# A change to a kernel

A Trainium2 kernel in raw Bass. Each change is traced through the code before it is run; then its result is given, and at the end why.

## The inputs

From the reference program:

~~~python
kernel_name = 'mk_decoder_preln_d1_seqx_r4_2e1123'
~~~

The reference program's inputs, by name, type and shape:

~~~text
x: float32 [32, 112, 256]
ctx_1024: float32 [32, 375, 256]
mask_BxSxS2_ik1: int32 [32, 112, 375]
L0_attn_norm1_w: float32 [256]
L0_attn_Wq: float32 [256, 256]
L0_attn_Wk: float32 [256, 256]
L0_attn_Wv: float32 [256, 256]
L0_attn_beta_w: float32 [256, 1]
L0_attn_beta_b: float32 [1]
L0_attn_Wo: float32 [256, 256]
L0_attn_alpha_logit: float32 [256]
L0_attn_norm2_w: float32 [256]
L0_attn_w_gate: float32 [256, 512]
L0_attn_w_up: float32 [256, 512]
L0_attn_w_down: float32 [512, 256]
L0_xattn_wq: float32 [256, 256]
L0_xattn_wk: float32 [256, 256]
L0_xattn_wv: float32 [256, 256]
L0_xattn_w_out: float32 [256, 256]
L0_ffn_gate_w: float32 [6, 256]
L0_ffn_gate_b: float32 [6]
L0_ffn_ew1: float32 [6, 256, 256]
L0_ffn_ew2: float32 [6, 256, 256]
L0_ffn_ew3: float32 [6, 256, 256]
L0_ffn_fc1: float32 [256, 256]
L0_ffn_fc2: float32 [256, 256]
L0_ffn_fc3: float32 [256, 256]
~~~

## The kernel

This version passes the check below. Parts that the changes do not touch are left out, as marked.

~~~python
from contextlib import ExitStack
import numpy as np
import concourse.bass as bass
from concourse import mybir
ALU = mybir.AluOpType
ACT = mybir.ActivationFunctionType
F32 = mybir.dt.float32
F32R = mybir.dt.float32r
BF16 = mybir.dt.bfloat16
I32 = mybir.dt.int32
AX = mybir.AxisListType.X
P = 128
B, T, D = 32, 112, 256
S2 = 375
HEADS, HD = 16, 16
FF = 512
NE, EW = 6, 256
GB = 4
G = B // GB
GT = GB * T
DC = D // P
FC = FF // P
KC = 3
KP = S2 // KC
S2E = S2 + 1
HPG = DC * (NE + 1)
FRONT = 4
LEVELS = (2, 4, 8, 16, 32, 64)
# ... lines 29 to 35 stand in the diff
DENSE = (3, 7)
HPB = 4
LN_EPS, RMS_EPS = 1e-5, 1e-6
M_SUNEG, M_LE, M_B1, M_BT = 0, 1, 2, 3
N_MASKS = 4 + len(LEVELS)
def shape_constants():
    t = np.arange(T)
    row, col = t[:, None], t[None, :]
    masks = np.zeros((T, N_MASKS, T), np.float32)
    masks[:, M_SUNEG] = np.where(col > row, -1.0, 0.0)
    masks[:, M_LE] = row <= col
# ... lines 47 to 51 left out
    keep = np.ones((P, GT), np.float32)
    keep[:, ::T] = 0.0
    return {"masks": masks, "ident": np.eye(P, dtype=np.float32), "keep": keep}
def decoder_layer(nc, io, out):
    with ExitStack() as ctx:
        def sb_in(scope):
            return lambda name, shape, dt=F32: scope.enter_context(nc.sbuf_tensor(name, shape, dt))
        def sem(name):
            return ctx.enter_context(nc.semaphore(name))
        sb = sb_in(ctx)
        psum = ctx.enter_context(nc.psum_tensor("psum", [P, 8, 512], F32))
        bank = [psum[:, i, :] for i in range(8)]
        x = sb("x_res", [T, B, D])
        ident = sb("ident_sb", [P, P])
# ... lines 66 to 76 left out
        rs = sb("rs", [T, 2, GB])
# ... lines 78 to 118 left out
        with ExitStack() as scope:
            w2 = sb_in(scope)
            for name in ("xk", "xv"):
                wparts[name] = tuple(w2(f"w{name}_{part}", [P, DC, D], F32R) for part in ("hi", "lo"))
            ctxT = w2("ctxT", [P, DC, S2])
            chi = w2("chi", [P, DC, S2E], F32R)
            clo = w2("clo", [P, DC, S2E], F32R)
            maskq = w2("maskq", [T, S2], I32)
            maskk = w2("maskk", [KP, KC, T], I32)
            biasq = w2("biasq", [T, RB, S2])
            flagk = w2("flagk", [KP, RB, KC, T], BF16)
            negbig = w2("negbig", [KP, KP], BF16)
            h2 = w2("h2", [T, D])
            h2T = w2("h2T", [P, DC, T])
            qhi = w2("qhi", [P, DC, T], F32R)
# ... lines 134 to 147 stand in the diff
            rden = w2("rden", [T, HEADS, 1])
            on = w2("on", [T, HEADS, HD])
            onT = w2("onT", [P, DC, T])
        with ExitStack() as scope:
            w3 = sb_in(scope)
            h3 = w3("h3", [T, GB, D])
            h3hi = w3("h3hi", [P, DC, GT], F32R)
            h3lo = w3("h3lo", [P, DC, GT], F32R)
            ehi = [w3("ehi0", [P, NE + 1, DC, EW], F32R)]
            sg3 = w3("sg3", [P, 2, GT])
            rhi = w3("rhi", [P, DC, NE], F32R)
# ... lines 159 to 163 left out
            cmp1 = w3("cmp1", [T, GB, NE, NE])
            rank = w3("rank", [T, GB, NE])
            wsum = w3("wsum", [T, GB, 1])
            gate = w3("gate", [T, GB, NE])
            hid3 = w3("hid3", [P, 2, GT])
            hid3hi = w3("hid3hi", [P, 2, DC, GT], F32R)
            hid3lo = w3("hid3lo", [P, 2, DC, GT], F32R)
        apart = {nc.gpsimd.engine: sem("pool_waited"), nc.vector.engine: sem("dve_waited")}
        names = """x_in0 x_in w_in2 router_in c_in c_in2 masks_in setup_pool setup_act setup_dve alpha_t alpha_d w_hi w_lo
            bn1 var1 rs1 xn1 h1 blog ht_ps ht_hi ht_lo q_ps k_ps v_ps q_sb va_sb v_scan tanh_b ksq kscale_a root_b kscale_b kscale_c kscale
            kt_sb kT_ps vt_ps kT_sb vt_sb gram_ps aq_ps negs cmask tri0a tri0 aT_sb
# ... lines 175 to 188 stand in the diff
            return 4 if isinstance(g, int) and g == 0 else 2
        def max_bank(row, hd):
            return (2, 6)[hd % 2] if is_row(row, 0) else 4 + hd % 2
        def over_rows(mask):
            return masks[:, mask, :].unsqueeze(1).broadcast_to([T, GB, T])
        def wait_apart(eng, semaphore, value):
            eng.wait_ge(semaphore, value)
# ... lines 196 to 203 stand in the diff
                                    ("gate", "L0_attn_w_gate", 1), ("up", "L0_attn_w_up", 1)):
                src = io[arg].rearrange("(c p) n -> p c n", p=P)
                for n in range(src.shape[2] // D):
                    pieces.append((src[:, :, cols(n, D)], [w[:, :, cols(n, D)] for w in wparts[name]], norm))
            src = io["L0_attn_w_down"].rearrange("(c p) n -> p c n", p=P)
            for n in range(FC // DC):
                pieces.append((src[:, cols(n, DC)], [w[:, cols(n, DC)] for w in wparts["down"]], None))
            for name, arg in (("xk", "xwk"), ("xv", "xwv")):
                pieces.append((io[arg].rearrange("(c p) n -> p c n", p=P), [w[:] for w in wparts[name]], None))
            return pieces
        pieces = split_weights()
# ... lines 215 to 221 left out
        def _(sp):
            def load_x(g, done):
                sp.dma_start(x[:, g * GB:(g + 1) * GB, :], io["x"][g * GB:(g + 1) * GB].rearrange("b t d -> t b d")).then_inc(s[done], 16)
            def load_piece(k):
                if k >= STAGES:
                    sp.wait_ge(s["w_lo"], k - STAGES + 1)
                sp.dma_start(stage[:, k % STAGES], pieces[k][0]).then_inc(s[f"stage{k % STAGES}"], 16)
# ... lines 229 to 231 left out
            for tile, name in ((keep, "keep"), (masks, "masks")):
                sp.dma_start(tile[:], io[name]).then_inc(s["masks_in"], 16)
# ... lines 234 to 237 left out
            for tile, name in ((xwq, "xwq"), (xwo, "xwo")):
                sp.dma_start(tile[:], io[name].rearrange("(c p) n -> p c n", p=P)).then_inc(s["w_in2"], 16)
            sp.dma_start(router[:], io["router"].rearrange("(c p) n -> p c n", p=P)).then_inc(s["router_in"], 16)
            def load_expert(k):
                n = PIECES + k
                if n - STAGES < PIECES:
                    sp.wait_ge(s["w_lo"], n - STAGES + 1)
                else:
                    sp.wait_ge(s3["w_lo"], k - STAGES + 1)
                sp.dma_start(stage[:, n % STAGES], io[("e1", "e3", "e2")[k % 3]][k // 3].rearrange("(c p) n -> p c n", p=P)).then_inc(s[f"stage{n % STAGES}"], 16)
            sp.wait_ge(s["vt_ps"], G)
            def load_context(t, par):
                b = t * RB + par
                if not is_row(b, 0):
                    sp.wait_ge(s2["c_lo"], b)
                sp.dma_start(ctxT[:], io["ctxT"][bass.ds(b, 1)].rearrange("a (c p) k -> p (a c) k", p=P)).then_inc(s2["ctx_in"], 16)
            def load_masks(t, par):
                b = t * RB + par
                if not is_row(b, 0):
                    sp.wait_ge(s2["flags"], b)
                ready = s2["mask_in"]
                sp.dma_start(maskq[:], io["mask"][bass.ds(b, 1)].rearrange("a q k -> (a q) k")).then_inc(ready, 16)
# ... lines 260 to 270 stand in the diff
                sp.dma_start(qst[par][ROWS:ROWS + 1].bitcast(F32), negm[:].bitcast(F32)).then_inc(s2["negm_in"], 16)
            def step(t, par, load=True, heads=True):
                if load:
                    load_masks(*ahead(t, par, 3))
                    load_context(*ahead(t, par, 3))
                if heads:
                    spread_heads(*ahead(t, par, 2))
# ... lines 278 to 296 stand in the diff
            with sp.Fori(0, ROUNDS) as t:
                for par in range(RB):
                    step(t, par)
            step(ROUNDS, 0, load=ROUNDS * RB + 3 < B)
            step(ROUNDS, 1, load=ROUNDS * RB + 4 < B)
            step(ROUNDS, 2, load=False)
            step(ROUNDS + 1, 0, load=False, heads=False)
            for k in range(STAGES, 3 * (NE + 1)):
                load_expert(k)
            with sp.Fori(0, G) as g:
                sp.wait_ge(s3["x_new"], (g + 1) * (NE + 1))
                sp.dma_start(out[bass.ds(g * GB, GB)].rearrange("b t d -> t b d"), x[:, bass.ds(g * GB, GB), :]).then_inc(s3["x_out"], 16)
            sp.wait_ge(s3["x_out"], 16 * G)
        @block.gpsimd
        def _(pool):
# ... lines 312 to 318 left out
            def powers(g):
                pool.wait_ge(s["var1"], g + 1)
                nc.gpsimd.tensor_tensor(rs[:], rs[:], half[:, 0:1, :].broadcast_to([T, 2, GB]), op=ALU.pow).then_inc(s["rs1"], 1)
            def key_scale(g):
                wait_apart(pool, s["ksq"], g + 1)
                nc.gpsimd.tensor_scalar(small[:, 2], small[:, 2], 1e-24, None, ALU.max).then_inc(s["kscale_b"], 1)
                pool.wait_ge(s["kscale_b"], g + 1)
                nc.gpsimd.tensor_tensor(small[:, 3], small[:, 2], half[:, 0, :], op=ALU.pow).then_inc(s["kscale_c"], 1)
                pool.wait_ge(s["kscale_c"], g + 1)
                pool.wait_ge(s["root_b"], g + 1)
                nc.gpsimd.tensor_tensor(small[:, 4], small[:, 3], small[:, 1], op=ALU.mult).then_inc(s["kscale"], 1)
# ... lines 330 to 339 stand in the diff
            def step(g, mlp=True, ahead=True):
                pool.wait_ge(s["negs"], g + 1)
                for n in range(len(LEVELS)):
                    nc.gpsimd.tensor_tensor(cT[:, n], negT[:], over_rows(M_BT + 1 + n), op=ALU.mult).then_inc(s["cmask"], 1)
                    if n == 2 and ahead:
                        powers(g + 1)
                if mlp:
                    add_attention(g - 1)
                if ahead:
                    root_beta(g + 1)
                    key_scale(g + 1)
# ... lines 351 to 373 left out
            def mask_bias(t, par):
                b = t * RB + par
                if not isinstance(b, int) or b >= RB:
                    pool.wait_ge(s2["sc_ps"], SLOTS * (b - RB + 1))
                wait_apart(pool, s2["mask_in"], 32 * (b + 1))
                nc.gpsimd.tensor_scalar(biasq[:, par, :], maskq[:], 1.0, -BIG, ALU.is_equal, ALU.mult)
                nc.gpsimd.tensor_scalar(flagk[:, par], maskk[:], 1.0, None, ALU.is_equal).then_inc(s2["flags"], 1)
            def step(t, par, power=True):
                mask_bias(*ahead(t, par, 2))
                if power:
                    rsqrt(*ahead(t, par, 3))
            mask_bias(0, 0)
# ... lines 386 to 391 stand in the diff
            step(0, 0)
            step(0, 1)
            step(0, 2)
            with pool.Fori(1, ROUNDS) as t:
                for par in range(RB):
                    step(t, par)
            for par in range(RB):
                step(ROUNDS, par, power=ROUNDS * RB + par + 3 < B)
            def rsqrt_group(g):
                pool.wait_ge(s3["stat"], g + 1)
# ... lines 402 to 408 stand in the diff
            nc.gpsimd.tensor_tensor(rlo[:], router[:], rhi[:].bitcast(F32), op=ALU.subtract).then_inc(s3["r_lo"], 1)
            for k in range(3 * (NE + 1)):
                n = PIECES + k
                if k == 0:
                    pool.wait_ge(s2["pv_done"], SLOTS * (B - 1) + PROBS)
                if k == 6:
                    pool.wait_ge(s2["x_new"], B)
                pool.wait_ge(s3["w_hi"], k + 1)
                nc.gpsimd.tensor_tensor(elo[k % 3][:, k // 3], stage[:, n % STAGES], ehi[k % 3][:, k // 3].bitcast(F32), op=ALU.subtract).then_inc(s3["w_lo"], 1)
                if k == 3 * FRONT + 2:
                    rsqrt_group(1)
# ... lines 420 to 422 left out
        def _(pe):
            def transpose_in(src, b0, b1, done):
                for c in range(DC):
                    for j in range(GB):
                        mm = pe.transpose(bank[b0 if c == 0 else b1][:, cols(j)], src[:, j, cols(c, P)], ident[0:T, 0:T])
                mm.then_inc(done, 1)
# ... lines 429 to 435 left out
            def weight_cols(name, m):
                return [tuple(w[:, c, cols(m, P)] for w in wparts[name]) for c in range(DC)]
            def token_cols(parts, j, chunks=DC):
                return [tuple(part[:, c, cols(j)] for part in parts) for c in range(chunks)]
# ... lines 440 to 444 left out
            def project_k1(g):
# ... lines 446 to 448 left out
                for j in range(GB):
                    mm = split_products(bank[4 + j // 2][0:T, cols(j % 2, D)], zip(token_cols((hThi, hTlo), j), chunks_of(wparts["k"])))
                mm.then_inc(s["k_ps"], 1)
            def project_q1(g):
                for m in range(DC):
                    mm = split_products(bank[2 + m][:, 0:GT], zip(weight_cols("q", m), chunks_of((hThi, hTlo))))
                mm.then_inc(s["q_ps"], 1)
            def project_v1(g, m):
                split_products(bank[m][:, 0:GT], zip(weight_cols("v", m), chunks_of((hThi, hTlo)))).then_inc(s["v_ps"], 1)
# ... lines 458 to 479 left out
            def mlp_down(p, rows=range(GB)):
                pe.wait_ge(s["hid_lo"], FC * (p + 1))
                for j in rows:
                    mm = split_products(bank[4 + j // 2][0:T, cols(j % 2, D)], zip(token_cols((hidhi, hidlo), j, FC), chunks_of(wparts["down"], FC)))
                if GB - 1 in rows:
                    mm.then_inc(s["down_ps"], 1)
            def transpose_v(g):
# ... lines 487 to 489 left out
                for j in range(GB):
                    for c in range(DC):
                        mm = pe.transpose(bank[4 + j // 2][0:T, (j % 2) * D + c * P:(j % 2) * D + (c + 1) * P], vs[:, c, cols(j)], ident[:])
# ... lines 493 to 497 left out
            def products_of_keys(g):
                pe.wait_ge(s["kT_sb"], g + 1)
                for j in range(GB):
                    for c in range(DC):
                        mm = pe.matmul(bank[4][0:T, cols(j)], kT[:, c, cols(j)], kT[:, c, cols(j)], start=c == 0, stop=c == DC - 1)
                mm.then_inc(s["gram_ps"], 1)
                project_v1(g, 1)
                for j in range(GB):
                    for c in range(DC):
                        mm = pe.matmul(bank[5][0:T, cols(j)], kT[:, c, cols(j)], qT[:, c, cols(j)], start=c == 0, stop=c == DC - 1)
                mm.then_inc(s["aq_ps"], 1)
            def double(g, n, mlp):
                for u in range(2):
# ... lines 511 to 519 left out
                    for j in (2 * u, 2 * u + 1):
                        mm = pe.matmul(bank[6 + u][0:T, cols(j % 2)], cT[:, n, j], tri[:, j], start=True, stop=True)
# ... lines 522 to 524 left out
                for u in range(2):
# ... lines 526 to 529 left out
                    if n < len(LEVELS) - 1:
                        for j in (2 * u, 2 * u + 1):
                            mm = pe.matmul(bank[u][0:T, cols(j % 2)], triT[:, j], xq[:, j], start=True, stop=True)
                        mm.then_inc(s["tps_t"], 1)
                    for j in (2 * u, 2 * u + 1):
                        mm = pe.matmul(bank[2 + u][0:T, cols(j % 2)], xq[:, j], triT[:, j], start=True, stop=True)
                    mm.then_inc(s["tps_tt"], 1)
            def solve_values(g):
                pe.wait_ge(s["triT_up"], 2 * len(LEVELS) * (g + 1))
                for j in range(GB):
                    mm = pe.matmul(bank[j // 2][0:T, cols(j % 2, D)], triT[:, j], vt[:, j], start=True, stop=True)
                mm.then_inc(s["y_ps"], 1)
            def attend(g):
                pe.wait_ge(s["y_sb"], g + 1)
                pe.wait_ge(s["aT_sb"], g + 1)
                for c in range(DC):
                    for j in range(GB):
                        mm = pe.matmul(bank[6 + c][:, cols(j)], y[:, j, cols(c, P)], aT[:, j], start=True, stop=True)
                mm.then_inc(s["oT_ps"], 1)
            def project_o(g):
                pe.wait_ge(s["oT_lo"], g + 1)
                for j in range(GB):
                    mm = split_products(bank[6 + j // 2][0:T, cols(j % 2, D)], zip(token_cols((oThi, oTlo), j), chunks_of(wparts["o"])))
# ... lines 553 to 592 left out
            def project_k(t, par, m):
                f = t * RB + par
                if m == 0:
                    pe.wait_ge(s2["c_lo"], f + 1)
                    if not is_row(f, 0):
                        pe.wait_ge(s2["v_sb"], 2 * f)
                split_products(bank[DENSE[m]][:, 0:S2E], zip(weight_cols("xk", m), chunks_of((chi, clo)))).then_inc(s2["k_ps"], 1)
            def transpose_h(t, par):
                f = t * RB + par
                pe.wait_ge(s2["h"], f + 1)
                pe.wait_ge(s2["k_lo"], DC * (f + 1))
                for c in range(DC):
                    mm = pe.transpose(bank[DENSE[1]][:, cols(c)], h2[:, cols(c, P)], ident[0:T, 0:T])
                mm.then_inc(s2["hT_ps"], 1)
            def project_q(t, par):
                f = t * RB + par
                pe.wait_ge(s2["hT_sb"], f + 1)
                for m in range(DC):
                    for c in range(DC):
                        mm = pe.matmul(bank[DENSE[1]][:, (DC + m) * T:(DC + m + 1) * T], xwq[:, c, cols(m, P)], h2T[:, c], start=c == 0, stop=c == DC - 1)
                mm.then_inc(s2["q_ps"], 1)
            def project_v(t, par, part):
                f = t * RB + par
                if part == 0:
                    pe.wait_ge(s2["q_lo"], f + 1)
                elif isinstance(f, int) and f < 2:
                    pe.wait_ge(s2["k_lo"], DC * f + 1)
                else:
                    pe.wait_ge(s2["x_new"], f - 2)
                for c3 in ((0, 1), (2,))[part]:
                    keys = [(chi[:, c, cols(c3, KP)], clo[:, c, cols(c3, KP)]) for c in range(DC)]
                    mm = split_products(bank[DENSE[1 - part]][0:KP, cols(c3 % 2, D)], zip(keys, chunks_of(wparts["xv"])))
                mm.then_inc(s2[("v01_ps", "v_ps")[part]], 1)
            def row_max(t, par, heads):
# ... lines 627 to 643 stand in the diff
                    pe.wait_ge(s2["negm_in"], 16 * (b + 1))
                    pe.wait_ge(s2["flags"], b + 1)
                pe.wait_ge(s2["exp"], SLOTS * b + q + 1)
# ... lines 647 to 655 stand in the diff
                c3 = q // HPB
                if q == 0 and not is_row(b, 0):
                    pe.wait_ge(s2["pv_sb"], b)
                pe.wait_ge(s2["exp"], SLOTS * b + q + 4)
                for i in range(HPB):
                    hd = HPB * (q % HPB) + i
                    row = 2 * HD * i
                    mm = pe.matmul(bank[6][row:row + 2 * HD, cols(hd // HPB)], vaug[par][:, c3, hd], pr[q % PROBS][:, i],
                                   start=q == 0, stop=c3 == KC - 1, skip_group_check=True)
                mm.then_inc(s2["pv_done"], 1)
            def transpose_o(t, par):
                p = t * RB + par
                pe.wait_ge(s2["pv_sb"], p + 1)
                if isinstance(p, int) and p >= B - 3:
                    pe.wait_ge(s2["v_sb"], 2 * B)
                    pe.wait_ge(s2["x_new"], p)
                else:
                    pe.wait_ge(s2["k_lo"], DC * (p + 3) + 1)
                for g4 in range(HPB):
                    mm = pe.transpose(bank[DENSE[0]][0:T, cols(g4, P)], pv[:, cols(g4)], ident[:])
                mm.then_inc(s2["ot_ps"], 1)
            def transpose_on(t, par):
                p = t * RB + par
                pe.wait_ge(s2["on"], p + 1)
                for c in range(DC):
                    mm = pe.transpose(bank[DENSE[0]][:, cols(c)], on[:].rearrange("q h d -> q (h d)")[:, cols(c, P)], ident[0:T, 0:T])
# ... lines 682 to 684 left out
                pe.wait_ge(s2["onT_sb"], p + 1)
                for c in range(DC):
                    mm = pe.matmul(bank[DENSE[0]][0:T, 0:D], onT[:, c], xwo[:, c], start=c == 0, stop=c == DC - 1)
                mm.then_inc(s2["wo_ps"], 1)
            def step(t, par, first=False, following=2):
                prev, nxt, far = ahead(t, par, -1), ahead(t, par, 1), ahead(t, par, 2)
                for q in range(SLOTS):
                    mask_scores(t, par, q)
                    score(t, par, q, 0)
                    if following >= 1 and q < HEADS // 2:
                        row_max(*nxt, (2 * q,))
# ... lines 696 to 707 stand in the diff
                        transpose_o(*prev)
                    if q == 4 and following >= 2:
                        transpose_h(*far)
                    if q == 5 and not first:
                        transpose_on(*prev)
                    if q == 6 and following >= 2:
                        project_q(*far)
                    if q == 7 and not first:
                        project_out(*prev)
                    if q == 8 and following >= 1:
# ... lines 718 to 723 left out
            def route(g, n):
                j, (hp, rp), c = n // (3 * DC), ((h3hi, rhi), (h3hi, rlo), (h3lo, rhi))[n // DC % 3], n % DC
                mm = pe.matmul(bank[2][0:T, cols(j, NE)], hp[:, c, cols(j)], rp[:, c], start=n % (3 * DC) == 0, stop=n % (3 * DC) == 3 * DC - 1)
                if n == GB * 3 * DC - 1:
                    mm.then_inc(s3["lg_ps"], 1)
            def half_expert(g, e, m, w):
                it = DC * e + m
                b0, done, left = ((4, "g_ps", "silu"), (6, "u_ps", "hid"))[w]
# ... lines 732 to 740 left out
                parts = [(wp[w][:, e, c, cols(m, P)], hp[:, c]) for wp, hp in ((ehi, h3hi), (elo, h3hi), (ehi, h3lo)) for c in range(DC)]
                for n, (wp, hp) in enumerate(parts):
                    mm = pe.matmul(bank[b0 + it % 2][:, 0:GT], wp, hp, start=n == 0, stop=n == len(parts) - 1)
                    if n == len(parts) - 1:
                        mm.then_inc(s3[done], 1)
# ... lines 746 to 751 left out
            def contract(g, e):
# ... lines 753 to 756 left out
                for j in range(GB):
                    parts = [(hp[:, e % 2, c, cols(j)], wp[2][:, e, c]) for hp, wp in ((hid3hi, ehi), (hid3hi, elo), (hid3lo, ehi)) for c in range(DC)]
                    for n, (hp, wp) in enumerate(parts):
                        mm = pe.matmul(bank[down_bank(e) + j // 2][0:T, cols(j % 2, D)], hp, wp, start=n == 0, stop=n == len(parts) - 1)
# ... lines 761 to 796 left out
            project_k(0, 1, 1)
            row_max(0, 0, range(10, 12))
            mlp_down(G - 1, range(0, GB // 2))
            row_max(0, 0, range(12, 14))
            mlp_down(G - 1, range(GB // 2, GB))
            row_max(0, 0, range(14, HEADS))
            transpose_h(0, 1)
            project_q(0, 1)
            pe.wait_ge(s["x_mlp"], G)
            transpose_max(0, 0)
            project_v(0, 1, 0)
# ... lines 808 to 814 stand in the diff
                for par in range(RB):
                    step(t, par)
            for par in range(RB):
                step(ROUNDS, par)
            step(ROUNDS + 1, 0, following=1)
            step(ROUNDS + 1, 1, following=0)
            for q in (SLOTS - 2, SLOTS - 1):
                weighted_values(ROUNDS + 1, 1, q)
            half_expert(0, 0, 0, 0)
            transpose_o(ROUNDS + 1, 1)
            half_expert(0, 0, 1, 0)
            transpose_on(ROUNDS + 1, 1)
            half_expert(0, 0, 0, 1)
            project_out(ROUNDS + 1, 1)
# ... lines 829 to 834 left out
        def _(act):
            act.dma_start(ident[:], io["ident"]).then_inc(s["c_in"], 16)
# ... lines 837 to 852 left out
            def copy_q1(g):
                act.wait_ge(s["q_ps"], g + 1)
# ... lines 855 to 866 left out
            def scale_values(g):
                act.wait_ge(s["vt_ps"], g + 1)
                for j in range(GB):
                    last = nc.scalar.activation(vt[:, j], bank[4 + j // 2][0:T, cols(j % 2, D)], ACT.Copy, scale=small[:, 1, j:j + 1])
# ... lines 871 to 876 left out
            def scale_keys(g):
                act.wait_ge(s["k_ps"], g + 1)
                for j in range(GB):
                    last = nc.scalar.activation(kt[:, j], bank[4 + j // 2][0:T, cols(j % 2, D)], ACT.Square, accum_out=small[:, 2, j:j + 1])
# ... lines 881 to 884 left out
                for j in range(GB):
                    last = nc.scalar.activation(kt[:, j], bank[4 + j // 2][0:T, cols(j % 2, D)], ACT.Copy, scale=small[:, 4, j:j + 1])
                last.then_inc(s["kt_sb"], 1)
            def high_context(t, par):
                f = t * RB + par
                act.wait_ge(s2["ctx_in"], 16 * (f + 1))
                if not is_row(f, 0):
                    act.wait_ge(s2["v_ps"], f)
                nc.scalar.copy(chi[:, :, 0:S2], ctxT[:]).then_inc(s2["c_hi"], 1)
# ... lines 894 to 896 left out
            def step(g, mlp=True, ahead=True):
# ... lines 898 to 902 left out
                act.wait_ge(s["v_ps"], DC * (g + 1))
# ... lines 904 to 931 left out
                else:
                    act.wait_ge(s2["ready"], 1)
# ... lines 934 to 944 left out
            act.wait_ge(s["setup_act"], 1)
            beta_tanh(0)
            scale_keys(0)
            act.wait_ge(s["alpha_d"], 1)
            step(0, mlp=False)
            step(1)
            with act.Fori(2, G - 1) as g:
                step(g)
            step(G - 1, ahead=False)
            def high_k(t, par, m):
                f = t * RB + par
# ... lines 956 to 963 stand in the diff
                nc.scalar.copy(h2T[:], bank[DENSE[1]][:, 0:2 * T]).then_inc(s2["hT_sb"], 1)
            def high_q(t, par):
                act.wait_ge(s2["q_ps"], t * RB + par + 1)
                nc.scalar.copy(qhi[:], bank[DENSE[1]][:, 2 * T:4 * T]).then_inc(s2["q_hi"], 1)
            def copy_v(t, par, part):
                act.wait_ge(s2[("v01_ps", "v_ps")[part]], t * RB + par + 1)
                if part == 0:
                    nc.scalar.copy(vaug[par][:, 0:2, :, 0:HD], bank[DENSE[1]][0:KP, :].rearrange("k (c h d) -> k c h d", c=2, d=HD)).then_inc(s2["v_sb"], 1)
                else:
                    nc.scalar.copy(vaug[par][:, 2, :, 0:HD], bank[DENSE[0]][0:KP, 0:D].rearrange("k (h d) -> k h d", d=HD)).then_inc(s2["v_sb"], 1)
            def negate_max(t, par):
                act.wait_ge(s2["mt_ps"], t * RB + par + 1)
                nc.scalar.mul(negm[:], bank[5][0:HEADS, 0:T], -1.0).then_inc(s2["negm"], 1)
            def exponentials(t, par, q):
                done = SLOTS * (t * RB + par) + q
                act.wait_ge(s2["sc_ps"], done + 1)
                act.wait_ge(s2["pv_done"], done + 1)
                nc.scalar.activation(pr[q % PROBS][:].rearrange("k i q -> k (i q)"), bank[q % 3][0:KP, 0:GT], ACT.Exp, scale=1.0 / HD ** 0.5).then_inc(s2["exp"], 1)
# ... lines 982 to 1044 left out
            act.wait_ge(s2["ready"], 2)
            copy_v(0, 1, 0)
            copy_v(0, 1, 1)
            high_context(0, 2)
            for par in range(RB):
                step(0, par, first=par == 0)
            with act.Fori(1, ROUNDS) as t:
                for par in range(RB):
                    step(t, par)
            for par in range(RB):
                step(ROUNDS, par, context=ROUNDS * RB + par + 3 < B)
            step(ROUNDS + 1, 0, following=1, context=False)
# ... lines 1057 to 1063 stand in the diff
            step(ROUNDS + 1, 1, following=0, context=False)
            copy_pv(ROUNDS + 1, 1)
            copy_on(ROUNDS + 1, 1)
            def high_hidden(g, it):
                e, m = it // DC, it % DC
                act.wait_ge(s3["hid"], HPG * g + it + 1)
                if e >= 2:
                    act.wait_ge(s3["d_ps"], (NE + 1) * g + e - 1)
                nc.scalar.copy(hid3hi[:, e % 2, m], hid3[:, it % 2]).then_inc(s3["hid_hi"], 1)
            def experts(g, ahead, split=False):
                for it in range(HPG):
# ... lines 1075 to 1095 left out
        def _(dve):
            def group_stats(g, done):
                for j in range(GB):
                    nc.vector.bn_stats(out=stats[:, j], in_=x[:, bass.ds(g * GB + j, 1), :].rearrange("t a d -> t (a d)")).then_inc(done, 1)
                wait_apart(dve, done, (GB + 1) * g + GB)
                for j in range(GB):
                    last = nc.vector.bn_aggr(out=mv[:, j], in_=stats[:, j])
                last.then_inc(done, 1)
                dve.wait_ge(done, (GB + 1) * (g + 1))
            def moments1(g):
# ... lines 1106 to 1108 left out
                nc.vector.tensor_scalar(rs[:, 0, :], mv[:, :, 1], LN_EPS, None, ALU.add)
                nc.vector.tensor_scalar(rs[:, 1, :], mv[:, :, 1], 1.0 + RMS_EPS, LN_EPS * RMS_EPS, ALU.mult, ALU.add).then_inc(s["var1"], 1)
            def normalise1(g, to, scale, done):
                for j in range(GB):
                    row = x[:, bass.ds(g * GB + j, 1), :].rearrange("t a d -> t (a d)")
                    last = nc.vector.tensor_scalar(to[:, j], row, mv[:, j, 0:1], rs[:, scale, j:j + 1], ALU.subtract, ALU.mult)
                last.then_inc(s[done], 1)
# ... lines 1116 to 1172 left out
            def low_context(t, par):
                dve.wait_ge(s2["c_hi"], t * RB + par + 1)
                nc.vector.tensor_tensor(clo[:, :, 0:S2], ctxT[:], chi[:, :, 0:S2].bitcast(F32), op=ALU.subtract).then_inc(s2["c_lo"], 1)
            def step(g, mlp=True, ahead=True):
# ... lines 1177 to 1180 left out
                eye = ident[0:T, 0:T].unsqueeze(1).broadcast_to([T, GB, T])
# ... lines 1182 to 1273 left out
            def normalise(t, par):
                b = t * RB + par
                nc.vector.bn_stats(out=stats[:, 0], in_=x_row(b)).then_inc(s2["bn"], 1)
                wait_apart(dve, s2["bn"], 2 * b + 1)
                nc.vector.bn_aggr(out=mv[:, 0], in_=stats[:, 0]).then_inc(s2["bn"], 1)
                dve.wait_ge(s2["bn"], 2 * b + 2)
                nc.vector.tensor_scalar(rs[:, 0, 0:1], mv[:, 0, 1:2], LN_EPS, None, ALU.add).then_inc(s2["stat"], 1)
                dve.wait_ge(s2["rs"], b + 1)
                if not is_row(b, 0):
                    dve.wait_ge(s2["hT_ps"], b)
                nc.vector.tensor_scalar(h2[:], x_row(b), mv[:, 0, 0:1], rs[:, 0, 0:1], ALU.subtract, ALU.mult).then_inc(s2["h"], 1)
            def low_k(t, par, m):
                dve.wait_ge(s2["k_hi"], DC * (t * RB + par) + m + 1)
                nc.vector.tensor_tensor(klo[:, m], bank[DENSE[m]][:, 0:S2E], khi[:, m].bitcast(F32), op=ALU.subtract).then_inc(s2["k_lo"], 1)
            def low_q(t, par):
                dve.wait_ge(s2["q_hi"], t * RB + par + 1)
                nc.vector.tensor_tensor(qlo[:], bank[DENSE[1]][:, 2 * T:4 * T].rearrange("p (m q) -> p m q", m=DC), qhi[:].bitcast(F32), op=ALU.subtract).then_inc(s2["q_lo"], 1)
            def maxima(t, par, heads):
                n = t * RB + par
                for hd in heads:
                    if hd == 0:
                        dve.wait_ge(s2["flags"], n + 1)
                    if hd >= 2:
                        dve.wait_ge(s2["smax"], HEADS * n + hd - 1)
                    wait_apart(dve, s2["max_ps"], HEADS * n + hd + 1)
                    nc.vector.tensor_tensor_reduce(out=junk[:, hd % 2, :], in0=bank[max_bank(n, hd)][0:T, 0:S2], in1=biasq[:, par, :], scale=1.0, scalar=-3e38,
                                                   op0=ALU.add, op1=ALU.max, accum_out=head(smax, hd).unsqueeze(1)).then_inc(s2["smax"], 1)
            def normalise_heads(t, par):
                p = t * RB + par
                dve.wait_ge(s2["ot_ps"], p + 1)
                o = bank[DENSE[0]][0:T, :].rearrange("q (h d) -> q h d", h=HEADS)
                nc.vector.reciprocal(rden[:], o[:, :, HD:HD + 1]).then_inc(s2["rden"], 1)
                dve.wait_ge(s2["rden"], p + 1)
                nc.vector.tensor_tensor(on[:], o[:, :, 0:HD], rden[:].broadcast_to([T, HEADS, HD]), op=ALU.mult).then_inc(s2["on"], 1)
# ... lines 1308 to 1311 left out
            def group_moments(g):
                group_stats(g, s3["bn"])
                nc.vector.tensor_scalar(rs[:, 0, :], mv[:, :, 1], LN_EPS, None, ALU.add).then_inc(s3["stat"], 1)
            def normalise_group(g):
                dve.wait_ge(s3["rs"], g + 1)
                if not (isinstance(g, int) and g == 0):
                    dve.wait_ge(s3["ht_ps"], g)
                for j in range(GB):
                    row = x[:, bass.ds(g * GB + j, 1), :].rearrange("t a d -> t (a d)")
                    last = nc.vector.tensor_scalar(h3[:, j], row, mv[:, j, 0:1], rs[:, 0, j:j + 1], ALU.subtract, ALU.mult)
# ... lines 1322 to 1325 left out
            def step(t, par, first=False, following=2, norm=True):
                prev, nxt, far = ahead(t, par, -1), ahead(t, par, 1), ahead(t, par, 2)
                for q in range(SLOTS):
                    if following >= 1 and q < HEADS // 2:
# ... lines 1330 to 1361 left out
            maxima(0, 0, range(10, HEADS))
# ... lines 1363 to 1369 left out
            with dve.Fori(1, ROUNDS) as t:
                for par in range(RB):
                    step(t, par)
            for par in range(RB):
                step(ROUNDS, par, norm=ROUNDS * RB + par + 3 < B)
            step(ROUNDS + 1, 0, following=1, norm=False)
            dve.wait_ge(s2["v_ps"], B)
            group_moments(0)
            normalise_group(0)
            step(ROUNDS + 1, 1, following=0, norm=False)
            low_h(0)
            normalise_heads(ROUNDS + 1, 1)
            add_row(ROUNDS + 1, 1)
# ... lines 1383 to 1420 left out
            def accumulate(g, e):
# ... lines 1422 to 1424 left out
                for j in range(GB):
                    row = x[:, bass.ds(g * GB + j, 1), :].rearrange("t a d -> t (a d)")
                    part = bank[down_bank(e) + j // 2][0:T, cols(j % 2, D)]
# ... lines 1428 to 1447 left out
                        if ahead and e == FRONT:
                            normalise_group(g + 1)
                if ahead:
                    low_h(g + 1)
                accumulate(g, NE)
                dve.wait_ge(s3["x_new"], (NE + 1) * (g + 1))
            dve.wait_ge(s2["x_new"], B)
            with dve.Fori(0, G - 1) as g:
                experts(g, True)
            experts(G - 1, False)
def kernel(**inputs):
# ... lines 1459 to 1467 stand in the diff
    arrays["beta_row"] = f["L0_attn_beta_w"].reshape(D)
    arrays["norm1_row"] = f["L0_attn_norm1_w"].reshape(D)
    for n in ("L0_attn_norm1_w", "L0_attn_norm2_w", "L0_attn_alpha_logit"):
        arrays[n] = np.ascontiguousarray(f[n].reshape(DC, P).T)
    arrays["mask"] = f["mask_BxSxS2_ik1"]
    arrays["maskT"] = np.ascontiguousarray(f["mask_BxSxS2_ik1"].transpose(0, 2, 1))
    arrays["ctxT"] = np.ascontiguousarray(f["ctx_1024"].transpose(0, 2, 1))
    arrays["xwq"] = split_heads(f["L0_xattn_wq"])
    arrays["xwk"] = split_heads(f["L0_xattn_wk"])
    arrays["xwv"] = np.ascontiguousarray(f["L0_xattn_wv"].T)
    arrays["xwo"] = np.ascontiguousarray(f["L0_xattn_w_out"].T)
    arrays["router"] = np.ascontiguousarray(f["L0_ffn_gate_w"].T)
    arrays["e1"] = np.ascontiguousarray(np.concatenate([f["L0_ffn_ew1"].transpose(0, 2, 1), f["L0_ffn_fc1"].T[None]]))
    arrays["e3"] = np.ascontiguousarray(np.concatenate([f["L0_ffn_ew3"].transpose(0, 2, 1), f["L0_ffn_fc2"].T[None]]))
    arrays["e2"] = np.ascontiguousarray(np.concatenate([f["L0_ffn_ew2"].transpose(0, 2, 1), f["L0_ffn_fc3"].T[None]]))
    arrays.update(shape_constants())
    nc = bacc.Bacc("TRN2", target_bir_lowering=False, num_devices=1)
    io = {n: nc.dram_tensor(f"in_{n}", a.shape, mybir.dt.from_np(a.dtype), kind="ExternalInput").ap() for n, a in arrays.items()}
# ... lines 1486 to 1489 left out
~~~

## The check

Each version is built for the chip and then run in the instruction-level simulator with its race detector on. The run must end, and the outputs must be finite and agree with the reference within bounds. A version can fail by a data race, a semaphore race, a deadlock, NaN or inf, wrong values, a read of memory that it has not written, or a refusal by the build. The simulator fills memory that was never written with NaN and refuses most reads of bytes that still belong to an earlier tile. The race detector takes semaphore waits and drains, with what follows from them, as order. Queue order serves between TensorE's matmuls and transposes, except in the row-tile case below; on another engine it does not order a compute instruction's write after an earlier compute instruction's read, whatever the distance. It also counts as data races, when nothing orders them, two engines on one PSUM bank and 32-partition quadrant, reads included; two matmuls from different row tiles of one tiling mode into one bank and quadrant; and two Pool instructions in which different Q7 cores both read or both write the same 16 partitions, the cores being counted from each operand's start partition. A wait on an engine's compute instruction covers its earlier compute instructions. Most reads of SBUF or PSUM bytes last written under another tensor's name are refused, padding included.

## Change 1, to the kernel above

~~~diff
--- before.py
+++ after.py
@@ -29,7 +29,9 @@
 SLOTS = KC * HEADS // 4
 PROBS = 4
 BIG = float(2 ** 40)
-ROWS = 3 * HD
+PAIRS = HEADS // 2
+PPC = PAIRS // DC
+ROWS = 3 * 2 * HD
 STAGES = 4
 RB = 3
 ROUNDS = (B - 3) // RB
@@ -134,14 +136,15 @@
             qlo = w2("qlo", [P, DC, T], F32R)
             khi = w2("khi", [P, DC, S2E], F32R)
             klo = w2("klo", [P, DC, S2E], F32R)
-            smax = w2("smax", [T, HEADS // DC, DC])
+            smax = w2("smax", [T, PPC, DC, 2])
             junk = w2("junk", [T, 2, S2])
-            ones = w2("ones", [HEADS, S2E], F32R)
+            w2("gap_a", [HEADS, S2E])
             negm = w2("negm", [HEADS, T], F32R)
             qst, kst, vaug = {}, {}, {}
             for i in (0, 2, 1):
-                qst[i] = w2(f"qst{i}", [ROWS + 1, HEADS // DC, DC, T], F32R)
-                kst[i] = w2(f"kst{i}", [ROWS + 1, HEADS // DC, DC, S2E], F32R)
+                qst[i] = w2(f"qst{i}", [ROWS + 1, PPC, DC, 2, T], F32R)
+                kst[i] = w2(f"kst{i}", [ROWS + 1, PPC, DC, S2E], F32R)
+                w2(f"gap_k{i}", [P, PPC, DC, S2E])
                 vaug[i] = w2(f"vaug{i}", [KP, KC, HEADS, 2 * HD])
             pr = [w2(f"pr{i}", [KP, HPB, T]) for i in range(PROBS)]
             pv = w2("pv", [P, HPB * T])
@@ -175,14 +178,16 @@
             xps xsb tps_t tps_tt tri_up triT_up y_ps y_sb oT_ps oT_hi oT_lo wo_ps x1_sb x1_sq rms_a rms x_plus h2_sb h2t_ps h2t_hi h2t_lo
             g_ps u_ps silu hid hid_hi hid_lo down_ps x_mlp""".split()
         s = {n: sem(n) for n in names + [f"stage{i}" for i in range(STAGES)]}
-        s2 = {n: sem("c_" + n) for n in """ones_in ctx_in c_hi c_lo mask_in ready bn flags stat rs h hT_ps hT_sb q_ps q_hi q_lo k_ps k_hi k_lo v01_ps v_ps v_sb qst0 qst1 qst2 kst0 kst1 kst2
+        s2 = {n: sem("c_" + n) for n in """cleared ctx_in c_hi c_lo mask_in ready bn flags stat rs h hT_ps hT_sb q_ps q_hi q_lo k_ps k_hi k_lo v01_ps v_ps v_sb qst0 qst1 qst2 kst0 kst1 kst2
             max_ps smax mt_ps negm negm_in sc_ps exp pv_done pv_sb ot_ps rden on onT_ps onT_sb wo_ps x_new""".split()}
         s3 = {n: sem("e_" + n) for n in """bn stat rs h ht_ps ht_hi ht_lo lg_ps logit ex prob cmp rank sel wsum gate g_ps u_ps silu hid hid_hi hid_lo d_ps x_new x_out r_hi r_lo w_hi w_lo""".split()}
         block = ctx.enter_context(nc.Block())
         def cols(j, width=T):
             return slice(j * width, (j + 1) * width)
+        def pair(stack, n):
+            return stack[:, n % PPC, n // PPC]
         def head(stack, hd):
-            return stack[:, hd % (HEADS // DC), hd // (HEADS // DC)]
+            return pair(stack, hd // 2)[:, hd % 2]
         def down_bank(e):
             return 0 if e < NE else 6
         def ht3_banks(g):
@@ -196,8 +201,8 @@
             eng.sem_inc(apart[eng.engine], 1)
         def ahead(t, par, rows):
             return t + (par + rows) // RB, (par + rows) % RB
-        def filled(t):
-            return t * 48 + 48
+        def filled(stack, t):
+            return {"kst": 48, "qst": 96}[stack] * (t + 1)
         def split_weights():
             pieces = []
             for name, arg, norm in (("q", "L0_attn_Wq", 0), ("k", "L0_attn_Wk", 0), ("v", "L0_attn_Wv", 0), ("o", "L0_attn_Wo", None),
@@ -260,11 +265,14 @@
                 sp.dma_start(maskk[:], io["maskT"][bass.ds(b, 1)].rearrange("a (c p) q -> p (a c) q", p=KP)).then_inc(ready, 16)
             def spread_heads(t, par):
                 b = t * RB + par
-                for tile, src, r, ready, count, done in ((kst, khi, 0, "k_hi", DC, "kst"), (kst, khi, 2, "k_hi", DC, "kst"), (kst, klo, 1, "k_lo", DC, "kst"),
-                                                         (qst, qhi, 0, "q_hi", 1, "qst"), (qst, qhi, 1, "q_hi", 1, "qst"), (qst, qlo, 2, "q_lo", 1, "qst")):
-                    sp.wait_ge(s2[ready], count * (b + 1))
-                    dst = tile[par][r * HD:(r + 1) * HD]
-                    sp.dma_start(dst.bitcast(F32), src[:].bitcast(F32)).then_inc(s2[f"{done}{par}"], 16)
+                for src, r, ready in ((khi, 0, "k_hi"), (khi, 2, "k_hi"), (klo, 1, "k_lo")):
+                    sp.wait_ge(s2[ready], DC * (b + 1))
+                    sp.dma_start(kst[par][cols(r, 2 * HD)].bitcast(F32), src[:].bitcast(F32)).then_inc(s2[f"kst{par}"], 16)
+                for src, r, ready in ((qhi, 0, "q_hi"), (qhi, 1, "q_hi"), (qlo, 2, "q_lo")):
+                    sp.wait_ge(s2[ready], b + 1)
+                    for e in range(2):
+                        dst = qst[par][cols(2 * r + e, HD), :, :, e]
+                        sp.dma_start(dst.bitcast(F32), src[cols(e, P // 2)].bitcast(F32)).then_inc(s2[f"qst{par}"], 16)
             def spread_max(t, par):
                 b = t * RB + par
                 sp.wait_ge(s2["negm"], b + 1)
@@ -278,19 +286,15 @@
                 spread_max(*ahead(t, par, 1))
             load_context(0, 0)
             load_masks(0, 0)
-            def load_ones(par):
-                sp.dma_start(kst[par][ROWS:ROWS + 1].bitcast(F32), ones[:].bitcast(F32)).then_inc(s2["ones_in"], 16)
             sp.wait_ge(s2["ready"], 1)
-            load_ones(0)
             load_context(0, 1)
             spread_heads(0, 0)
             load_masks(0, 1)
             sp.wait_ge(s["x_mlp"], G)
-            load_ones(1)
-            load_ones(2)
             load_context(0, 2)
             load_masks(0, 2)
             spread_max(0, 0)
+            sp.wait_ge(s2["ready"], 2)
             spread_heads(0, 1)
             for k in range(STAGES):
                 load_expert(k)
@@ -330,10 +334,15 @@
             def rsqrt(t, par):
                 pool.wait_ge(s2["stat"], t * RB + par + 1)
                 nc.gpsimd.tensor_tensor(rs[:, 0, 0:1], rs[:, 0, 0:1], half[:, 0, 0:1], op=ALU.pow).then_inc(s2["rs"], 1)
+            def clear_stack(i):
+                nc.gpsimd.memset(qst[i][0:ROWS].bitcast(F32), 0.0).then_inc(s2["cleared"], 1)
+                pool.wait_ge(s2["cleared"], 2 * i + 1)
+                nc.gpsimd.memset(kst[i][ROWS:ROWS + 1].bitcast(F32), 1.0).then_inc(s2["cleared"], 1)
+                pool.wait_ge(s2["cleared"], 2 * i + 2)
             def stack_constants():
                 pool.wait_ge(s["y_ps"], G)
+                clear_stack(0)
                 nc.gpsimd.memset(vaug[0][:], 1.0)
-                nc.gpsimd.memset(ones[:].bitcast(F32), 1.0)
                 for part in (chi, clo):
                     nc.gpsimd.memset(part[:, :, S2:S2E].bitcast(F32), 0.0)
                 nc.gpsimd.tensor_scalar(negbig[:], ident[0:KP, 0:KP], -BIG, None, ALU.mult).then_inc(s2["ready"], 1)
@@ -386,6 +395,8 @@
             rsqrt(0, 1)
             mask_bias(0, 1)
             pool.wait_ge(s["x_mlp"], G)
+            clear_stack(1)
+            clear_stack(2)
             nc.gpsimd.memset(vaug[1][:], 1.0)
             nc.gpsimd.memset(vaug[2][:], 1.0).then_inc(s2["ready"], 1)
             rsqrt(0, 2)
@@ -402,7 +413,7 @@
                 nc.gpsimd.tensor_tensor(rs[:, 0, :], rs[:, 0, :], half[:, 0, :], op=ALU.pow).then_inc(s3["rs"], 1)
             rsqrt_group(0)
             for stack in ("qst1", "kst1"):
-                pool.wait_ge(s2[stack], filled(ROUNDS + 1))
+                pool.wait_ge(s2[stack], filled(stack[:3], ROUNDS + 1))
             pool.wait_ge(s["router_in"], 16)
             nc.gpsimd.tensor_copy(rhi[:], router[:]).then_inc(s3["r_hi"], 1)
             pool.wait_ge(s3["r_hi"], 1)
@@ -627,17 +638,17 @@
                 n = t * RB + par
                 for hd in heads:
                     if hd == 0:
-                        pe.wait_ge(s2[f"qst{par}"], filled(t))
-                        pe.wait_ge(s2[f"kst{par}"], filled(t))
+                        pe.wait_ge(s2[f"qst{par}"], filled("qst", t))
+                        pe.wait_ge(s2[f"kst{par}"], filled("kst", t))
                         if not is_row(n, 0):
                             pe.wait_ge(s2["negm"], n)
                     if hd >= 2:
                         pe.wait_ge(s2["smax"], HEADS * n + hd - 1)
-                    pe.matmul(bank[max_bank(n, hd)][0:T, 0:S2E], head(qst[par][0:ROWS], hd), head(kst[par][0:ROWS], hd), start=True, stop=True).then_inc(s2["max_ps"], 1)
+                    pe.matmul(bank[max_bank(n, hd)][0:T, 0:S2E], head(qst[par][0:ROWS], hd), pair(kst[par][0:ROWS], hd // 2), start=True, stop=True).then_inc(s2["max_ps"], 1)
             def transpose_max(t, par):
                 n = t * RB + par
                 pe.wait_ge(s2["smax"], HEADS * (n + 1))
-                pe.transpose(bank[5][0:HEADS, 0:T], smax[:].rearrange("q h m -> q (h m)"), ident[0:T, 0:T]).then_inc(s2["mt_ps"], 1)
+                pe.transpose(bank[5][0:HEADS, 0:T], smax[:].rearrange("q h m e -> q (h m e)"), ident[0:T, 0:T]).then_inc(s2["mt_ps"], 1)
             def mask_scores(t, par, q):
                 b = t * RB + par
                 if q == 0:
@@ -647,9 +658,10 @@
                 flags = flagk[:, par, q // HPB, :].unsqueeze(1).broadcast_to([KP, HPB, T])
                 pe.matmul(bank[q % 3][0:KP, 0:GT], negbig[:], flags, start=True, stop=False, skip_group_check=True)
             def score(t, par, q, i):
-                hd = HPB * (q % HPB) + i
-                mm = pe.matmul(bank[q % 3][0:KP, cols(i)], head(kst[par], hd)[:, cols(q // HPB, KP)], head(qst[par], hd), start=False, stop=True, skip_group_check=True)
-                if i == HPB - 1:
+                n = HPB // 2 * (q % HPB) + i
+                both = pair(qst[par], n).rearrange("r e q -> r (e q)")
+                mm = pe.matmul(bank[q % 3][0:KP, cols(i, 2 * T)], pair(kst[par], n)[:, cols(q // HPB, KP)], both, start=False, stop=True, skip_group_check=True)
+                if i == HPB // 2 - 1:
                     mm.then_inc(s2["sc_ps"], 1)
             def weighted_values(t, par, q):
                 b = t * RB + par
@@ -696,12 +708,10 @@
                     score(t, par, q, 1)
                     if following >= 1 and q < HEADS // 2:
                         row_max(*nxt, (2 * q + 1,))
-                    score(t, par, q, 2)
                     if q >= 2:
                         weighted_values(t, par, q - 2)
                     elif not first:
                         weighted_values(*prev, SLOTS - 2 + q)
-                    score(t, par, q, 3)
                     if q in (1, 2) and following >= 2 and not first:
                         project_k(*far, q - 1)
                     if q == 3 and not first:
@@ -808,7 +818,7 @@
             project_v(0, 1, 1)
             project_k(0, 2, 0)
             project_k(0, 2, 1)
-            pe.wait_ge(s2["ones_in"], 16 * RB)
+            pe.wait_ge(s2["ready"], 2)
             for par in range(RB):
                 step(0, par, first=par == 0)
             with pe.Fori(1, ROUNDS) as t:
@@ -956,8 +966,8 @@
                 act.wait_ge(s2["k_ps"], DC * f + m + 1)
                 if m == 0 and not is_row(f, 0):
                     before = ahead(t, par, -1)
-                    act.wait_ge(s2[f"kst{before[1]}"], filled(before[0]))
-                    act.wait_ge(s2[f"qst{before[1]}"], filled(before[0]))
+                    act.wait_ge(s2[f"kst{before[1]}"], filled("kst", before[0]))
+                    act.wait_ge(s2[f"qst{before[1]}"], filled("qst", before[0]))
                 nc.scalar.copy(khi[:, m], bank[DENSE[m]][:, 0:S2E]).then_inc(s2["k_hi"], 1)
             def copy_h(t, par):
                 act.wait_ge(s2["hT_ps"], t * RB + par + 1)
@@ -1057,7 +1067,7 @@
             act.wait_ge(s2["v_ps"], B)
             high_expert(0)
             for stack in ("qst1", "kst1"):
-                act.wait_ge(s2[stack], filled(ROUNDS + 1))
+                act.wait_ge(s2[stack], filled(stack[:3], ROUNDS + 1))
             high_expert(1)
             act.wait_ge(s2["sc_ps"], SLOTS * (B - 1))
             high_expert(2)
@@ -1459,9 +1469,9 @@
     import concourse.bacc as bacc
     from concourse.bass_utils import run_bass_kernel_spmd
     f = {n: np.ascontiguousarray(a) for n, a in inputs.items()}
-    heads_last = (2, 8, HD)
+    by_pair = (DC, PPC, 2, HD)
     def split_heads(w):
-        return np.ascontiguousarray(w.T.reshape(D, *heads_last).transpose(0, 1, 3, 2).reshape(D, D))
+        return np.ascontiguousarray(w.T.reshape(D, *by_pair).transpose(0, 1, 3, 4, 2).reshape(D, D))
     arrays = {n: f[n] for n in (
         "x", "L0_attn_norm1_w", "L0_attn_Wq", "L0_attn_Wk", "L0_attn_Wv", "L0_attn_beta_b", "L0_attn_Wo",
         "L0_attn_alpha_logit", "L0_attn_norm2_w", "L0_attn_w_gate", "L0_attn_w_up", "L0_attn_w_down", "L0_ffn_gate_b")}
~~~

### Trace

1. Hunks in order.
- Constants: PAIRS=8, PPC=4, ROWS 48→96.
- Tiles: smax becomes [T,4,2,2], `ones` becomes `gap_a`, qst [97,4,2,2,112], kst [97,4,2,376], with `gap_k{i}` added.
- Semaphores: `ones_in` becomes `cleared`. New `pair`; `head` goes through it; `filled(stack, t)` is 48 or 96 per round.
- SP: three kst DMAs and six qst DMAs per row. `load_ones` is gone; a wait for ready>=2 comes before `spread_heads(0, 1)`.
- Pool: `clear_stack` memsets qst rows 0-95 and kst row 96.
- PE: row_max uses 96 rows; score handles two heads per matmul; the start wait moves from `ones_in` to `ready`.
- ACT and Pool: `filled` calls. Host: `split_heads` order.

2. Space. Old qst was 8*2*112*4=7168 bytes per partition; new is 4*2*2*112*4=7168. Old kst was 24064; new is 12032 plus a gap of 12032. smax stays 64 bytes and `gap_a` equals `ones` at 1504. Every later address is kept. The gaps are never accessed.

3. Host order against the K DMA. A column within chunk c is now (e, d, n'), so the partition of khi is 64e+4d+n'. `kst[par][cols(r, 2 * HD)]` is [32,4,2,376] and the source is [128,2,376]. In element order, source partition 4*p+n' goes to row 32r+p, slot n'. With p=16e+d this is 64e+4d+n', which agrees. The blocks are hi, lo, hi at r=0,1,2.

4. Q DMA. For r=1, e=1, `cols(2 * r + e, HD)` is rows 48-63, slot e=1, with source partitions 64-127. Source partition 64+4d+n' goes to row 48+d, slot n'. Matching kst r=1 has head e=1 at rows 32+16..47+16, that is 48-63: they agree. The q blocks hi, hi, lo face k hi, lo, hi. Both sides hold 16*8*112=64*2*112 elements. The partition stays in dim 0 of both patterns, and later destination steps stay inside the row: n' and c merge as 8 steps of 224 elements.

5. Does the wrong head leak into a pair product? Slot e needs zero in the other head's 16 rows. `memset(qst[i][0:ROWS]...)` writes 0-95 once, and no DMA ever targets those other rows: r and e always select row block 2r+e with slot e. The zeros therefore survive all eleven rounds.

6. Row 96. negm rows come from `"q h m e -> q (h m e)"`: index 4n'+2c+e. qst row 96 is laid out (n',c,e,T), the same order. Head hd=2n+e with n=4c+n' gives 8c+2n'+e, which is the original head number in the reshape (DC,PPC,2,HD). Values and output keep natural order, so they match.

7. Score. q=5: n=2*1+i, so 2 and 3, heads 4-7 at columns 0-447. `weighted_values` takes hd=4*1+i from pr[:, i], which matches. The last trip, q=11, gives n=6,7 and keys 250-374. K=97, stationary 125 columns, moving 224, output 224 fp32, inside a bank. The mask matmul starts over 448 columns, and both scores add with start=False. Mask matmul K=125 and score K=97 both start at partition 0, so no pair of row tiles arises. PE order covers them. row_max at K=96 also starts at 0.

8. First writer before first read. qst0: Pool clears it, later `then_inc(s2["ready"], 1)` fires, SP waits ready>=1 before `spread_heads(0, 0)`, and PE waits qst0 at 96. Six DMAs of 16 give 96. kst gives 3*16=48. The chain orders the memset before DMA writes and before the PE read. Row 96 of kst is read by score only, after `pe.wait_ge(s2["ready"], 2)`, and ready 2 comes after clear_stack(1) and (2). qst1 DMAs follow SP's ready>=2, and qst2 DMAs come later still.

9. Pool cores. The kst memset starts at partition 96, so core 0 counts there, where other Pool tiles use core 6. Is anything unordered with it? `pool.wait_ge(s2["cleared"], 2 * i + 1)` precedes it and covers all earlier Pool work; 2i+2 follows it. For i=0,1,2 the waits are 1,2 / 3,4 / 5,6, each exactly the count reached. Only Pool increments `cleared`.

10. Deadlock around ready 2. Pool needs x_mlp=G, as before; mask_bias(0,1) needs `load_masks(0, 1)`, issued earlier on SP. SP reaches the ready wait after `spread_max(0, 0)`, which needs negm from PE's `transpose_max(0, 0)`, which waits on x_mlp and smax, not on ready 2. No cycle.

11. Reuse of the stacks. In step b SP writes stack (b+2)%3, last read in step b-1. It first waits k_hi at 2(b+3), which needs `project_k(*far, 1)` at q=2 of step b, behind all step b-1 scores on PE. The three kst waits come first on SP, so the qst DMAs are covered too. ACT's overwrite of khi waits both stacks at `filled`: a middle trip t=4 gives 240 and 480; the end, t=10, gives 528 and 1056, with rounds 0-10 for par 1. `stack[:3]` yields the keys.

12. Moved increment. sc_ps now fires before `weighted_values(q - 2)` instead of after it. Does a wait lean on that? exponentials has its own pv_done wait; mask_bias guards flags read by the mask matmuls; `act.wait_ge(s2["sc_ps"], SLOTS * (B - 1))` formerly left weighted slots 10 and 11 of b=30 pending and now also leaves 9, which reads the same vaug0 and the pr and bank 6 class. No new kind of tensor becomes uncovered.

13. Earlier write under qst0. The region was first written by a DMA after q_hi; now Pool writes it at y_ps=G, over partitions 0-95. Which stage-one tensor lies there, at an address between `ones` and vaug0, stands in lines 78-118, left out. On both sides, `ones` and vaug0 were already memset at that very moment. For stacks 1 and 2 the clear follows x_mlp=G, like vaug1. This one stays undecided on the page, but nothing printed contradicts it.

14. DVE smax. `head(smax, hd).unsqueeze(1)` is [T,1] through two indexings, and 16 distinct words cover the tile before the transpose to [16,112]. The accumulate slots match step 6.

15. Weighing. Layout, counts, zero rows and stack reuse all close. The riskiest new access is the qst0 memset, whose later readers are closed by SP's `sp.wait_ge(s2["ready"], 1)`; its stage-one neighbour is unseen. The forecast is that the version passes; a data race at that memset would be the alternative.

Verdict before the run: it passes the check (chance of passing: 82 in 100).

### Result

The version passed the check. It also gave the right result on a Trainium2 chip.

## Why change 1 passed

A near version failed with a data race:

~~~text
RaceCondition: Serialization hazard (Pool instruction with Q7 core 6 writing SBUF partitions 96-111 then Pool instruction with Q7 core 0 writing SBUF partitions 96-111): the earlier instruction is Pool instruction #130 and engine Pool is only synchronized with Pool instructions through #127 when the current instruction issues; two Q7 cores both reading, or both writing, the same 16 SBUF partitions at the same time can corrupt data and hang the Pool engine (seen on trn2 hardware). Make the Pool engine wait for the earlier instruction's completion before it issues the current one.
Earlier instruction:
I-494 :  PL Memset out=[dt.float32@qst0_set:[[1792, 97], [1, 1792]]] mode=Const constant=0 
[cut]
~~~

From that version to this one:

~~~diff
--- before.py
+++ after.py
@@ -179,5 +179,5 @@
             g_ps u_ps silu hid hid_hi hid_lo down_ps x_mlp""".split()
         s = {n: sem(n) for n in names + [f"stage{i}" for i in range(STAGES)]}
-        s2 = {n: sem("c_" + n) for n in """ctx_in c_hi c_lo mask_in ready bn flags stat rs h hT_ps hT_sb q_ps q_hi q_lo k_ps k_hi k_lo v01_ps v_ps v_sb qst0 qst1 qst2 kst0 kst1 kst2
+        s2 = {n: sem("c_" + n) for n in """cleared ctx_in c_hi c_lo mask_in ready bn flags stat rs h hT_ps hT_sb q_ps q_hi q_lo k_ps k_hi k_lo v01_ps v_ps v_sb qst0 qst1 qst2 kst0 kst1 kst2
             max_ps smax mt_ps negm negm_in sc_ps exp pv_done pv_sb ot_ps rden on onT_ps onT_sb wo_ps x_new""".split()}
         s3 = {n: sem("e_" + n) for n in """bn stat rs h ht_ps ht_hi ht_lo lg_ps logit ex prob cmp rank sel wsum gate g_ps u_ps silu hid hid_hi hid_lo d_ps x_new x_out r_hi r_lo w_hi w_lo""".split()}
@@ -336,10 +336,12 @@
                 nc.gpsimd.tensor_tensor(rs[:, 0, 0:1], rs[:, 0, 0:1], half[:, 0, 0:1], op=ALU.pow).then_inc(s2["rs"], 1)
             def clear_stack(i):
-                nc.gpsimd.memset(qst[i][:].bitcast(F32), 0.0)
-                nc.gpsimd.memset(kst[i][ROWS:ROWS + 1].bitcast(F32), 1.0)
+                nc.gpsimd.memset(qst[i][0:ROWS].bitcast(F32), 0.0).then_inc(s2["cleared"], 1)
+                pool.wait_ge(s2["cleared"], 2 * i + 1)
+                nc.gpsimd.memset(kst[i][ROWS:ROWS + 1].bitcast(F32), 1.0).then_inc(s2["cleared"], 1)
+                pool.wait_ge(s2["cleared"], 2 * i + 2)
             def stack_constants():
                 pool.wait_ge(s["y_ps"], G)
+                clear_stack(0)
                 nc.gpsimd.memset(vaug[0][:], 1.0)
-                clear_stack(0)
                 for part in (chi, clo):
                     nc.gpsimd.memset(part[:, :, S2:S2E].bitcast(F32), 0.0)
~~~

Each `clear_stack` writes kst row 96 with a memset whose operand starts at partition 96, so Q7 core 0 serves it. Pool writes that start at partition 0 and reach partition 96 use core 6 there.

In the near version `memset(qst[i][:]...)` covered 97 partitions, so core 6 wrote partition 96. The memset of `kst[i][ROWS:ROWS + 1]` followed with no wait. The message names core 6 then core 0 writing 96-111 and prints the qst0 memset as the earlier instruction. The later one is cut, so it is likely the kst0 row.

Three things hold now. `qst[i][0:ROWS]` stops at partition 95 and needs only cores 0 to 5. `pool.wait_ge(s2["cleared"], 2 * i + 1)` also covers earlier Pool work, such as the 125-partition `flagk` write before `clear_stack(1)`. `pool.wait_ge(s2["cleared"], 2 * i + 2)` completes the core 0 write before `vaug`, on 125 partitions from 0, brings core 6 back. Row 96 of qst needs no clearing, since the `negm` DMA fills it.

The deciding rule, that two cores must not both write the same 16 partitions unordered, comes from the check and the message. The GPSIMD page adds that consecutive Pool instructions are no barrier between cores.

The trace in hindsight. The forecast was right. Step 9 decided it: core 0 against core 6 at partition 96, and the `cleared` waits 1 to 6.

Step 5 says "all eleven rounds". ROUNDS is 9, so stacks 0 and 1 are filled in eleven rounds and stack 2 in ten.

Step 12 is right that slot 9 becomes pending, but its close is loose. Slot 9 reads pr1, while slots 10 and 11 read pr2 and pr3. The better reason is that row 31 still uses every pr tile afterwards.

Step 13 rested on left-out lines, and step 15 ranked that doubt above the core hazard. The result settles both for the check: no race at the early qst0 memset, none from the earlier `sc_ps`.

To carry over. When a change adds a Pool write that starts at a nonzero partition, work out which Q7 core serves each 16-partition group from that start, and check for a completion wait both before and after it against Pool writes that reach the same group through another core.
